# A change to a kernel

A Trainium2 kernel in raw Bass for eight cores. Each change is traced through the code before it is run; then its result is given, and at the end why.

## The inputs

From the reference program:

~~~python
kernel_name = 'mk_hybrid_d1_jaxref_1024_317c5b'
~~~

The reference program's inputs, by name, type and shape, before any split over the cores:

~~~text
L0_attn_a_x: float32 [8, 2048, 1024]
L0_attn_a_q_proj_weight: float32 [1024, 1024]
L0_attn_a_k_proj_weight: float32 [1024, 1024]
L0_attn_a_v_proj_weight: float32 [1024, 1024]
L0_attn_a_o_proj_weight: float32 [1024, 1024]
L0_attn_b_Wq: float32 [1024, 1024]
L0_attn_b_Wv: float32 [1024, 1024]
L0_attn_b_Wg: float32 [1024, 1024]
L0_attn_b_Wo: float32 [1024, 1024]
L0_attn_b_beta: float32 [16]
L0_attn_b_ln_gamma: float32 [1024]
L0_attn_b_ln_beta: float32 [1024]
L0_ffn_gw1: float32 [256, 1024]
L0_ffn_gb1: float32 [256]
L0_ffn_gw2: float32 [8, 256]
L0_ffn_gb2: float32 [8]
L0_ffn_qWm: float32 [1024, 1024]
L0_ffn_qU: float32 [8, 1024, 16]
L0_ffn_qS: float32 [8, 16]
L0_ffn_qV: float32 [8, 16, 1024]
L0_ffn_qb: float32 [1024]
L0_ffn_kWm: float32 [1024, 1024]
L0_ffn_kU: float32 [8, 1024, 16]
L0_ffn_kS: float32 [8, 16]
L0_ffn_kV: float32 [8, 16, 1024]
L0_ffn_kb: float32 [1024]
L0_ffn_vWm: float32 [1024, 1024]
L0_ffn_vU: float32 [8, 1024, 16]
L0_ffn_vS: float32 [8, 16]
L0_ffn_vV: float32 [8, 16, 1024]
L0_ffn_vb: float32 [1024]
L0_ffn_oWm: float32 [1024, 1024]
L0_ffn_oU: float32 [8, 1024, 16]
L0_ffn_oS: float32 [8, 16]
L0_ffn_oV: float32 [8, 16, 1024]
L0_ffn_ob: float32 [1024]
~~~

## The kernel

This version passes the check below. Parts that the changes do not touch are left out, as marked.

~~~python
import numpy as np
import ml_dtypes
import concourse.bass as bass
import concourse.mybir as mybir
from concourse.bass_utils import run_bass_kernel_spmd
F32 = mybir.dt.float32
BF16 = mybir.dt.bfloat16
AF = mybir.ActivationFunctionType
ALU = mybir.AluOpType
AX = mybir.AxisListType
D = 1024
T = 2048
ND = 8
NT = 16
NP = 8
DH = 64
CH = 512
EPS = 1e-5
ASCALE = float(DH) ** -0.5
NRING = 6
FFN = ("f1", "f2")
class Grp:
    def __init__(self, kind, L, args, n, w, by="v"):
        self.kind, self.L, self.args = kind, L, args
        self.n, self.w, self.by = n, w, by
        self.f = self.rel = self.bank = None
        self.before = None
class Cyc:
    def __init__(self, g, tk, last):
        self.g, self.tk, self.last = g, tk, last
        self.tiles = []
        self.pv = self.dn = None
class Att:
    def __init__(self, L, h, p, n):
        self.L, self.h, self.p = L, h, p
        self.n = n
        self.gi = None
class Plan:
    def __init__(self):
        self.steps = []
        self.at = {}
        self.nf = self.nv = self.na = 0
        self.nt = self.ncy = self.nd = self.ng = 0
        self.tick = 0
        self.later = []
        self.banks = [7]
        self.turn = 0
        self.bank_user = {}
        self.cnt = {}
        self.raws = {}
        self.norms = []
    def step(self, *a):
        self.steps.append(a)
    def count(self, name, key=None, n=1):
        self.cnt[name] = self.cnt.get(name, 0) + n
        if key is not None:
            self.at[key] = self.cnt[name]
        return self.cnt[name]
    def delay(self, d, key, *a):
        self.later.append((self.tick + d, key, a))
    def flush(self, upto=None, key=None):
        keep = []
        for due, k, a in self.later:
            if (upto is not None and due <= upto) or (key is not None and k == key):
                self.special(a)
            else:
                keep.append((due, k, a))
        self.later = keep
    def special(self, a):
        if a[0] == "neg":
            self.count("neg", ("neg",) + a[1:])
        elif a[0] == "rs":
            self.count("rs", ("rs",) + a[1:])
        elif a[0] == "ln2":
            self.count("ln2", ("ln2",) + a[1:])
        self.step(*a)
    def advance(self):
        self.tick += 1
        self.flush(upto=self.tick)
    def begin(self, grp):
        bank = self.banks[self.turn % len(self.banks)]
        self.turn += 1
        grp.bank = bank
        grp.before = self.bank_user.get(bank)
        self.bank_user[bank] = grp
        self.nf += 1
        grp.f = self.nf
        self.at[("f", grp.kind, grp.L) + grp.args] = grp.f
    def atoms(self, grp, i0, i1):
        if i0 == 0:
            if grp.kind == "T":
                self.flush(key=("ln", grp.L, grp.args[0]))
            self.begin(grp)
        self.step("F", grp, i0, i1)
        if i1 == grp.n:
            if grp.by == "v":
                self.nv += 1
                grp.rel = self.nv
                self.at[("v", grp.kind, grp.L) + grp.args] = grp.rel
            else:
                self.na += 1
                grp.rel = self.na
                self.at[("a", grp.kind, grp.L) + grp.args] = grp.rel
            self.step("fe", grp)
            self.after(grp)
    def after(self, grp):
        L, k, a = grp.L, grp.kind, grp.args
# ... lines 108 to 111 left out
            self.count("sq", ("sqq", L) + a)
            self.step("sq", L, "Q", a[0], a[1], a[2])
        elif k == "NQ":
            self.delay(1, ("neg", L) + a, "neg", L, a[0], a[1])
        elif k == "O" and a[1] == 1:
            t = a[0]
            self.step("xs", L, t)
# ... lines 119 to 133 left out
        elif k in ("EK", "EQ", "EO") and a[-1] == 1:
            self.raw_next(L, grp.rel)
    def raw_next(self, L, rel):
        if self.raws[L]:
            self.step("rl", L, self.raws[L].pop(0), rel)
    def xl(self, L, t):
        if L in FFN:
            self.count("ob", ("ob", L, t))
        self.step("xl", L, t)
    def norm(self, L, t):
        self.count("ln1", ("ln1", L, t))
        self.step("ln1", L, t)
        self.delay(1, ("ln", L, t), "rs", L, t)
        self.delay(2, ("ln", L, t), "ln2", L, t)
    def dense(self, items):
        for it in items:
            if isinstance(it, Grp):
                self.atoms(it, 0, it.n)
                self.advance()
            else:
                self.do(it)
    def do(self, st):
        self.step(*st)
    def snap(self):
        return (self.nf, self.nv, self.na)
def build_plan():
    P = Plan()
    def o_items(L, tiles, by="v"):
        out = []
        for i, t in enumerate(tiles):
            if t == 0:
                out += [("xl", L, x) for x in range(3)]
            out += [Grp("O", L, (t, 0), ND, 1.0), Grp("O", L, (t, 1), ND, 1.0)]
            if L != "f2" and i > 0:
                out.append(Grp("T", L, (tiles[i - 1],), ND, 0.35, by))
        if L != "f2":
            out.append(Grp("T", L, (tiles[-1],), ND, 0.35, by))
        return out
    def kq_items(L, h, p, k_ch):
        out = []
        if L in FFN:
            if k_ch:
                out += [Grp("EK", L, (p, i), 4, 0.35) for i in range(2)]
            out += [Grp("EQ", L, (h, p, i), 4, 0.35) for i in range(2)]
        elif (h, p) != (1, NP - 1):
            nx = (h, p + 1) if p + 1 < NP else (1, 0)
            out += [("wl", L, "K") + nx, ("wl", L, "Q") + nx]
        ks = [Grp("K", L, (p, ch), ND, 1.0) for ch in k_ch]
        qs = [Grp("Q", L, (h, p, cl), ND, 1.0) for cl in range(2)]
        nk = [Grp("NK", L, (p, ch // 2), 2, 1.0) for ch in k_ch[::2]]
        nq = Grp("NQ", L, (h, p), 2, 1.0)
        for g in nk + [nq]:
            P.at[("nid", g.kind, L) + g.args] = len(P.norms)
            P.norms.append(g)
        if len(ks) == 4:
            out += ks[:3] + [nk[0], ks[3], qs[0], nk[1], qs[1], nq]
        elif len(ks) == 2:
            out += ks + [qs[0], nk[0], qs[1], nq]
        else:
            out += qs + [nq]
        return out
    def do(st):
        if st[0] == "xl":
            P.xl(st[1], st[2])
        elif st[0] == "wl":
            P.count("wl" + st[2], st)
            P.step("wl", st)
        else:
            P.step(*st)
    P.do = do
    def attention(L, h, jobs):
        P.banks, P.turn = [7], 0
# ... lines 206 to 232 left out
        for items, by in jobs:
# ... lines 234 to 236 left out
                 for k in range(len(cyc))]
        done_w = 0.0
        credit = 0.0
        qi, ai = 0, 0
        def fill(k, must):
            nonlocal qi, ai, done_w, credit
            while qi < len(queue):
                it, by, early = queue[qi]
                if not isinstance(it, Grp):
                    P.do(it)
                    qi += 1
                    continue
                if credit <= 0 and not must:
                    return
                if it.kind == "Q" and k < early:
                    return
                a1 = it.n if must else min(it.n, ai + max(1, int(credit / it.w + 0.999)))
                P.atoms(it, ai, a1)
                credit -= (a1 - ai) * it.w
                done_w += (a1 - ai) * it.w
                ai = a1
                if ai == it.n:
                    qi, ai = qi + 1, 0
                    return
        pend = []
        def close(c):
            P.step("PV", c)
            pend.append(c)
            if len(pend) == 2 or c.last:
                P.nd += 1
                for x in pend:
                    x.dn = P.nd
                P.step("D", list(pend))
                pend.clear()
            if c.last:
                P.step("ge", c.g, c)
                P.count("cx", ("cx", L, h, c.g.p))
                P.step("gn", c.g)
        for k, c in enumerate(cyc):
            P.step("S", c)
            P.step("E", c)
# ... lines 278 to 296 left out
                fill(k, True)
            P.advance()
        close(cyc[-1])
        while qi < len(queue):
            fill(len(cyc), True)
    P.banks, P.turn = [7, 0, 1, 2, 3], 0
    do(("wl", "a", "V", 0, 0))
# ... lines 304 to 307 left out
    def do_x(st):
        if st[0] == "norm":
            P.norm("x", st[1])
        else:
            do(st)
    P.do = do_x
    items = [("norm", 0)]
# ... lines 315 to 318 left out
    P.flush(upto=P.tick + 5)
    jobs = []
# ... lines 321 to 330 left out
    P.flush(upto=P.tick + 5)
    jobs = []
# ... lines 333 to 337 left out
    P.flush(upto=P.tick + 5)
    def tail(L):
        P.banks, P.turn = [7, 0, 1, 2, 3], 0
        P.step("att_off", P.nt, P.nv)
        P.dense(o_items(L, list(range(8, NT)), "a"))
        P.flush(upto=P.tick + 5)
    def ffn(L):
        seq = [x for p in range(NP) for x in (("K", 0, p), ("Q", 0, p))] + [("Q", 1, 0)]
        for p in range(1, NP):
            seq.append(("Q", 1, p))
            if p <= 4:
                seq += [("O", 2 * p - 2), ("O", 2 * p - 1)]
        P.raws[L] = seq
        P.step("f_load", L, P.ncy, P.nd)
        P.count("lr", ("lr", L))
        P.count("gl", ("gl", L))
        for key in ("Uv", "Uk", "Uq", ("V", 0), ("V", 1), ("V", 2)):
            P.step("rl", L, key, 0)
        if L == "f1":
            tail("a")
        else:
            b_tail()
        P.count("gate", ("gate", L))
        P.step("gate", L, P.nv, P.na, P.ng)
        for key in (("V", 3), ("V", 4), ("V", 5)):
            P.step("rl", L, key, 0)
        items = []
        for blk in range(ND):
            items += [Grp("EV", L, (blk, j), 1, 1.0) for j in range(2)]
        for m in range(NT):
            items += [Grp("V", L, (m, j), ND, 1.0) for j in range(2)]
        items += kq_items(L, 0, 0, (0, 1, 2, 3))
        P.dense(items)
        P.flush(upto=P.tick + 5)
        jobs = []
        for p in range(1, NP):
            jobs.append((kq_items(L, 0, p, (0, 1, 2, 3)), p))
        jobs.append((kq_items(L, 1, 0, ()), NP))
        attention(L, 0, jobs)
        P.flush(upto=P.tick + 5)
        jobs = []
        P.count("ol", ("ol", L))
        P.step("o_load", L)
        eo = []
        for blk in range(ND):
            eo.append([Grp("EO", L, (blk, j), 1, 1.0) for j in range(2)])
        for p in range(1, NP):
            its = kq_items(L, 1, p, ())
            if p <= 4:
                its += eo[2 * p - 2] + eo[2 * p - 1]
            jobs.append((its, p))
        jobs.append((o_items(L, list(range(8))), NP))
        attention(L, 1, jobs)
        P.flush(upto=P.tick + 5)
# ... lines 392 to 395 left out
        P.banks, P.turn = [7, 0, 1, 2, 3, 4, 5, 6], 0
# ... lines 397 to 420 left out
    def b_tail():
        P.dense(o_items("b", list(range(12, NT)), "a"))
        P.flush(upto=P.tick + 5)
# ... lines 424 to 428 left out
def _mk_consts():
    identb = np.eye(128, dtype=np.float32).astype(ml_dtypes.bfloat16)
    ones = np.ones((128, 128), dtype=ml_dtypes.bfloat16)
    p = np.arange(128)[:, None]
    f = np.arange(128)[None, :]
    tri = (f >= p).astype(np.float32)
    tri2 = np.concatenate([tri, tri], axis=1).astype(ml_dtypes.bfloat16)
    selp = np.zeros((128, 8), dtype=np.float32)
    for q in range(128):
        selp[q, q // 16] = 1.0
    return dict(IDENTB=identb, ONES=ones, TRI=tri2, SELP=selp)
ARENA = {"x": ("XB", None), "a": ("XA", "XB"), "f1": ("XB", "XA"),
         "b": ("XA", "XB"), "f2": ("XB", "XA")}
NEXT = {"x": "a", "a": "f1", "f1": "b", "b": "f2"}
SRC = {"x": "xin", "a": "xin", "f1": "Xs", "b": "Xs", "f2": "Xs"}
DST = {"a": "Xs", "f1": "Xs", "b": "Xs", "f2": "y"}
class Eng:
    def __init__(self, eng):
        self.e = eng
        self.seen = {}
    def wait_ge(self, sem, v):
        if v and v > self.seen.get(sem.name, 0):
            self.seen[sem.name] = v
            self.e.wait_ge(sem, v)
def build_program():
    nc = bass.Bass("TRN2", target_bir_lowering=False)
    P = build_plan()
    at = P.at
    dr = {}
    def din(name, shape, dtype=F32):
        dr[name] = nc.dram_tensor(name, shape, dtype, kind="ExternalInput")
# ... lines 460 to 483 left out
    dr["y"] = nc.dram_tensor("y", [T, D], F32, kind="ExternalOutput")
    dr["Xs"] = nc.dram_tensor("Xs", [T, D], F32, kind="Internal")
    def sb(name, shape, dt):
        return nc.alloc_sbuf_tensor(name, shape, dt)
    XA = sb("XA", [128, 16384], BF16)
    XB = sb("XB", [128, 16384], BF16)
    KT = sb("KT", [128, 16384], BF16)
    VT = sb("VT", [128, 16384], BF16)
    W1 = sb("W1", [128, 8192], BF16)
    ARE = {"XA": XA, "XB": XB}
    IDENTB = sb("IDENTBs", [128, 128], BF16)
    ONES = sb("ONESs", [128, 128], BF16)
    TRI = sb("TRIs", [128, 256], BF16)
    SELP = sb("SELPs", [128, 8], F32)
    CST = sb("CST", [128, 64], F32)
    FBQ, FBK = CST[:, 0:8], CST[:, 8:16]
    GB1, GB2 = CST[:, 16:18], CST[:, 18:26]
    FS = CST[:, 26:30]
    BETA, GAM, BET = CST[:, 30:38], CST[:, 38:46], CST[:, 46:54]
    EPSC = CST[:, 54:55]
    GW2 = sb("GW2s", [128, 16], F32)
    LAM = sb("LAM", [128, 8], F32)
    NGAM = sb("NGAM", [128, 8], F32)
    CAR = sb("CAR", [128, 8], F32)
    SM = sb("SM", [128, 96], F32)
    NEGC = sb("NEGC", [128, 16], F32)
    KMX = sb("KMX", [128, 32], F32)
    PRT = sb("PRT", [128, 128], F32)
    STT = [sb(f"STT{i}", [128, 12], F32) for i in range(2)]
    MV = [sb(f"MV{i}", [128, 2], F32) for i in range(2)]
    RSD = [sb(f"RSD{i}", [128, 2], F32) for i in range(2)]
    MISC = sb("MISC", [128, 29 * 1024], BF16)
    mo = [0]
    def misc(n):
        a = MISC[:, mo[0]:mo[0] + n]
        mo[0] += n
        return a
    RING = [misc(1024) for _ in range(NRING)]
    QT = [misc(1024) for _ in range(2)]
    KS = misc(1024)
    QS = misc(1024)
    RAWB = [misc(2048) for _ in range(2)]
    RAW = [a.bitcast(F32) for a in RAWB]
    LVT = {x: misc(1024) for x in "kqv"}
    LU = {x: misc(1024) for x in "kqv"}
    LVT["o"], LU["o"] = LVT["v"], LU["v"]
    SQ = misc(2048)
    DN = misc(1024).bitcast(F32)
    PVF = [misc(1024).bitcast(F32) for _ in range(2)]
    RB = [misc(1024).bitcast(F32) for _ in range(2)]
    OB = misc(2048).bitcast(F32)
# ... lines 535 to 537 left out
    VB = MISC[:, 4096:6144].bitcast(F32)
    YB = [[MISC[:, i * 4096 + d * 512:i * 4096 + (d + 1) * 512] for d in range(ND)]
          for i in range(2)]
    YQ = [MISC[:, 8192 + d * 512:8192 + (d + 1) * 512] for d in range(ND)]
    ST = [MISC[:, 12288 + i * 1024:12288 + (i + 1) * 1024].bitcast(F32) for i in range(2)]
    BM = [MISC[:, 14336 + i * 1024:14336 + (i + 1) * 1024].bitcast(F32) for i in range(4)]
    Z1 = [MISC[:, 18432 + i * 1024:18432 + (i + 1) * 1024].bitcast(F32) for i in range(2)]
    GT = [[VT[:, 8192 + i * 4096 + d * 512:8192 + i * 4096 + (d + 1) * 512]
           for d in range(ND)] for i in range(2)]
    BW = {"bv": KT[:, 0:8192], "bq": KT[:, 8192:16384], "bg": VT[:, 0:8192]}
    PSD = [nc.alloc_psum_tensor(f"psd{i}", [128, 1024], F32) for i in range(2)]
    PSX = [nc.alloc_psum_tensor(f"psx{i}", [128, 512], F32) for i in range(4)]
    BK = [PSD[0][:, 0:512], PSD[0][:, 512:1024], PSD[1][:, 0:512], PSD[1][:, 512:1024],
          PSX[0][:], PSX[1][:], PSX[2][:], PSX[3][:]]
    PVB = [BK[4], BK[5]]
    DENB = BK[6]
    def xcol(name, dt, t0, n):
        o = (t0 // 1024) * 8192 + dt * 1024 + t0 % 1024
        return ARE[name][:, o:o + n]
    def xt(L, dt, t0, n):
        return xcol(ARENA[L][0], dt, t0, n)
    def ctx(L, dt, t0, n):
        return xcol(ARENA[L][1], dt, t0, n)
    def xo(L, t):
        base = (8192 if L == "x" else 0) + (t % 3) * 2048
        return ARE[ARENA[L][0]][:, base:base + 2048].bitcast(F32)
    def xn(L, t):
        base = (8192 if L == "x" else 0) + 6144 + (t % 2) * 1024
        return ARE[ARENA[L][0]][:, base:base + 1024]
    sem = nc.alloc_semaphore
    sSC, sPV, sDN, sFL = sem("t_score"), sem("t_pv"), sem("t_den"), sem("t_grp")
    aEX, aNG, aRS, aGE, aYQ, aGT, aBS = (sem("s_exp"), sem("s_neg"), sem("s_rstd"), sem("s_grp"),
                                         sem("s_ysq"), sem("s_gate"), sem("s_bst"))
    vFE, vGE, vCX, vLN, vXN, vPR, vGT, vBS, vBA, vSF = (
        sem("v_grp"), sem("v_pvout"), sem("v_ctx"), sem("v_stat"), sem("v_xn"), sem("v_pool"),
# ... lines 573 to 575 left out
    dXS = [sem(f"d_xs{i}") for i in range(3)]
    dRW = [sem(f"d_raw{i}") for i in range(6)]
    dWL = {"V": sem("d_wv"), "O": sem("d_wo"), "K": [sem("d_wk0"), sem("d_wk1")],
           "Q": [sem("d_wq0"), sem("d_wq1")]}
    dCO, dLR, dOL, dGL = sem("d_const"), sem("d_lr"), sem("d_ol"), sem("d_gl")
    dBW = [sem(f"d_bw{d}") for d in range(ND)]
    sGA = sem("t_gate")
    aLM = sem("s_lam")
    aSF = sem("s_self")
    consts = [(IDENTB[:], "IDENTB"), (ONES[:], "ONES"), (TRI[:], "TRI"), (SELP[:], "SELP"),
              (FBQ, "fbq"), (FBK, "fbk"), (GB1, "gb1"), (GB2, "gb2"), (FS, "fS"),
              (BETA, "bbeta"), (GAM, "bgam"), (BET, "bbet"), (GW2[:], "gw2"), (OB, "fbo")]
    dv = {}
    n = {"xl": [0] * 3, "xs": [0] * 3}
    for st in P.steps:
        if st[0] == "xl":
# ... lines 592 to 604 left out
    for st in P.steps:
# ... lines 606 to 616 left out
    def rawplace(L, s_):
        if s_ < 2:
            return RAW[s_]
        o = 8192 + (s_ - 2) * 2048
        return ARE[ARENA[L][1]][:, o:o + 2048].bitcast(F32)
    def raw(key):
        return rawplace(key[0], rawslot[key])
    NGV, NGA = 16, 3
    def gate_v(L, n_):
        return (at[("gate", L)] - 1) * NGV + n_
    with nc.Block("main") as blk:
        @blk.tensor
        def _(t_):
# ... lines 630 to 632 left out
            def operands(g):
# ... lines 634 to 639 left out
                if k in ("V", "K", "Q", "bv", "bq", "bg"):
# ... lines 641 to 643 left out
                    for tt in range(hi + 1):
                        if ("v", "T", prev, tt) in at:
                            t.wait_ge(vFE, at[("v", "T", prev, tt)])
                        else:
                            t.wait_ge(aGE, at[("a", "T", prev, tt)])
                if k == "V":
                    if L == "a":
                        t.wait_ge(dWL["V"], 16)
                    else:
                        t.wait_ge(vFE, at[("v", "EV", L, 7, 1)])
                elif k in ("K", "Q"):
                    if L in FFN:
# ... lines 656 to 673 left out
                elif k == "O":
# ... lines 675 to 678 left out
                    else:
# ... lines 680 to 682 left out
                        else:
                            t.wait_ge(vFE, at[("v", "EO", L, 7, 1)])
                elif k == "T":
                    t.wait_ge(vXN, at[("ln2", L, a[0])])
                elif k == "bs":
                    if a[1] == 0:
                        t.wait_ge(vFE, at[("v", "bq", "b", a[0], 7)])
                    else:
                        t.wait_ge(aYQ, 8 * a[0] + 8)
# ... lines 692 to 734 left out
                    c, w = a
                    src = YB[c % 2][i] if w == 0 else YQ[i]
                    return mm(o, ONES[:], src, start=st, stop=sp)
            t.wait_ge(dCO, 16 * 14)
            for st in P.steps:
                if st[0] == "F":
                    g = st[1]
# ... lines 742 to 804 left out
                elif st[0] == "gate":
                    L = st[1]
# ... lines 807 to 823 left out
        def _(s_):
            s = Eng(s_)
            gates = [0]
            nself = [0]
            s.wait_ge(dCO, 16 * 14)
            for st in P.steps:
                if st[0] == "E":
                    c = st[1]
                    g = c.g
                    s.wait_ge(aNG, at[("neg", g.L, g.h, g.p)])
                    sc = ASCALE if g.L == "a" else 1.0
                    col = (g.gi - 1) % 16
                    for (cl, q0, _, ti) in c.tiles:
# ... lines 837 to 842 left out
                        r = RING[(ti - 1) % NRING].rearrange("p (a n) -> p a n", a=2)[:, :, q0:CH]
                        s_.activation(r, pd, AF.Exp, bias=NEGC[:, col:col + 1],
                                      scale=sc).then_inc(aEX, 1)
                elif st[0] == "neg":
                    _, L, h, p = st
                    sc = ASCALE if L == "a" else 1.0
                    gi = at[("att", L, h, p)]
                    col = (gi - 1) % 16
                    s.wait_ge(vFE, at[("v", "NQ", L, h, p)])
                    s_.activation(NEGC[:, col:col + 1], KMX[:, 16 + col:17 + col], AF.Ln).then_inc(aSF, 1)
                    nself[0] += 1
                    s.wait_ge(aSF, nself[0])
                    s_.activation(NEGC[:, col:col + 1], NEGC[:, col:col + 1], AF.Exp,
                                  scale=0.5).then_inc(aSF, 1)
                    nself[0] += 1
                    s.wait_ge(aSF, nself[0])
                    s_.mul(NEGC[:, col:col + 1], NEGC[:, col:col + 1], -sc).then_inc(aNG, 1)
                elif st[0] == "rs":
                    _, L, tt = st
                    s.wait_ge(vLN, at[("ln1", L, tt)])
                    s_.activation(RSD[tt % 2][:, 0:1], MV[tt % 2][:, 1:2], AF.Ln,
                                  bias=EPSC).then_inc(aSF, 1)
                    nself[0] += 1
                    s.wait_ge(aSF, nself[0])
                    s_.activation(RSD[tt % 2][:, 1:2], RSD[tt % 2][:, 0:1], AF.Exp,
                                  scale=-0.5).then_inc(aRS, 1)
                elif st[0] == "fe" and st[1].by == "a":
                    g = st[1]
                    L, a = g.L, g.args
# ... lines 872 to 899 left out
                elif st[0] == "gate":
                    L = st[1]
# ... lines 902 to 909 left out
        def _(v_):
            v = Eng(v_)
            nself = [0]
            gates = [0]
            car_at = {}
            def chain(ins):
                nself[0] += 1
                ins.then_inc(vSF, 1)
            def join():
                v.wait_ge(vSF, nself[0])
            chain(v_.memset(EPSC, EPS))
            v.wait_ge(dCO, 16 * 14)
            chain(v_.tensor_scalar(NGAM[:], GAM, -1.0, None, ALU.mult))
            for st in P.steps:
                if st[0] == "fe" and st[1].by == "v":
                    g = st[1]
                    L, a, k, o = g.L, g.args, g.kind, BK[g.bank]
                    v.wait_ge(sFL, g.f)
# ... lines 928 to 958 left out
                    elif k == "NQ":
                        h, p = a
                        col = 16 + (at[("att", L, h, p)] - 1) % 16
                        chain(v_.reduce_max(KMX[:, 14:15], o, AX.X))
                        join()
                        v.wait_ge(vFE, g.rel - 1)
                        ins = v_.tensor_mul(KMX[:, col:col + 1], KMX[:, 14:15], KMX[:, p:p + 1])
                    elif k in ("EV", "EO"):
                        b, j = a
                        key = (L, ("V" if k == "EV" else "O", b))
# ... lines 969 to 1015 left out
                elif st[0] == "ge":
# ... lines 1017 to 1021 left out
                    v_.tensor_copy(PVF[1], PVB[1])
                    v_.tensor_copy(DN, DENB).then_inc(vGE, 1)
                elif st[0] == "gn":
                    g = st[1]
                    v.wait_ge(vGE, g.gi)
                    chain(v_.reciprocal(DN, DN))
                    join()
                    for cl in range(2):
                        for q in range(4):
                            q0 = 64 * cl + 32 * (q // 2)
                            ins = v_.tensor_copy(RB[cl][32 * q:32 * q + 32, :], DN[q0:q0 + 32, :])
                    chain(ins)
                    join()
                    if g.L in FFN and g.h == 0 and g.p == 0:
                        for tt in (13, 14, 15):
                            v.wait_ge(dXS[tt % 3], dv[("xs", "a" if g.L == "f1" else "b", tt)])
                    for cl in range(2):
                        ins = v_.tensor_mul(ctx(g.L, g.p, g.h * 1024 + cl * CH, CH), PVF[cl], RB[cl])
                    ins.then_inc(vCX, 1)
                elif st[0] == "ln1":
                    _, L, tt = st
                    if L == "x":
                        v.wait_ge(dXL[tt % 3], dv[("xl", L, tt)])
                    else:
                        v.wait_ge(vFE, at[("v", "O", L, tt, 1)])
# ... lines 1047 to 1050 left out
                    join()
                    v_.bn_aggr(MV[tt % 2][:], STT[tt % 2][:]).then_inc(vLN, 1)
                elif st[0] == "ln2":
                    _, L, tt = st
                    v.wait_ge(vLN, at[("ln1", L, tt)])
                    v.wait_ge(aRS, at[("rs", L, tt)])
                    if ("f", "T", L, tt - 2) in at:
                        v.wait_ge(sFL, at[("f", "T", L, tt - 2)])
                    v_.tensor_scalar(xn(L, tt), xo(L, tt), MV[tt % 2][:, 0:1], RSD[tt % 2][:, 1:2],
                                     ALU.subtract, ALU.mult).then_inc(vXN, 1)
                elif st[0] == "pr":
                    _, L, tt = st
# ... lines 1063 to 1093 left out
                elif st[0] == "gate":
                    L = st[1]
                    base = gates[0] * NGV
                    nv_ = [base]
                    def gi_(ins):
                        nv_[0] += 1
                        ins.then_inc(vGT, 1)
                    def gj():
                        v.wait_ge(vGT, nv_[0])
# ... lines 1103 to 1130 left out
                elif st[0] == "o_load" and st[1] in FFN:
                    L = st[1]
                    key = (L, "Uo")
                    v.wait_ge(dRW[rawslot[key]], rawval[key])
                    v.wait_ge(sFL, at[("f", "EV", L, 7, 1)])
                    v_.tensor_scalar(LU["o"], raw(key), SM[:, 63:64], None, ALU.mult).then_inc(vGT, 1)
        @blk.gpsimd
        def _(g_):
            g = Eng(g_)
            for st in P.steps:
                if st[0] == "wl":
                    _, L, x, h, p = st[1]
                    if x == "V":
                        g_.dma_start(W1[:].rearrange("q (i j) -> q i j", i=ND),
# ... lines 1145 to 1162 left out
                elif st[0] == "sq":
# ... lines 1164 to 1176 left out
                    o = (nid % 2) * 1024 + i * CH
                    g_.tensor_mul(SQ[:, o:o + CH], src, src).then_inc(gSQ, 1)
                elif st[0] == "mk":
                    for (cl, s0, m, ti) in st[1].tiles:
                        if m:
                            g.wait_ge(aEX, ti)
                            r = RING[(ti - 1) % NRING].rearrange("p (a n) -> p a n", a=2)[:, :, s0:s0 + 128]
                            g_.tensor_mul(r, r, TRI[:].rearrange("p (a n) -> p a n", a=2)
                                          ).then_inc(gMK, 1)
                elif st[0] == "xl" and st[1] in FFN:
                    _, L, tt = st
                    g.wait_ge(dXL[tt % 3], dv[("xl", L, tt)])
                    g_.tensor_add(xo(L, tt), xo(L, tt), OB).then_inc(gOB, 1)
                elif st[0] == "f_load":
                    L = st[1]
# ... lines 1192 to 1195 left out
                elif st[0] == "o_load" and st[1] in FFN:
                    L = st[1]
# ... lines 1198 to 1204 left out
                elif st[0] == "b_load":
                    g.wait_ge(sPV, st[1])
                    g.wait_ge(sDN, st[2])
                    for d in range(ND):
                        for x in ("bv", "bq", "bg"):
                            g_.dma_start(BW[x][:, d * 1024:(d + 1) * 1024],
                                         dr["bW" + x[1]][d]).then_inc(dBW[d], 16)
        @blk.sync
        def _(p_):
            p = Eng(p_)
            for dst, name in consts:
                p_.dma_start(dst, dr[name][:]).then_inc(dCO, 16)
            for st in P.steps:
                if st[0] == "xl":
                    _, L, tt = st
                    if L == "x":
                        if tt >= 3:
                            p.wait_ge(vXN, at[("ln2", L, tt - 3)])
                    else:
                        p.wait_ge(sFL, at[("f", "bg", "b", 1, 7)] if L == "b" else at[("base", L)])
                        if tt >= 3:
                            p.wait_ge(dXS[tt % 3], dv[("xs", L, tt - 3)])
                            if L != "f2":
                                p.wait_ge(vXN, at[("ln2", L, tt - 3)])
                        if L != "a":
                            before = {"f1": "a", "b": "f1", "f2": "b"}[L]
                            p.wait_ge(dXS[tt % 3], dv[("xs", before, tt)])
                    p_.dma_start(xo(L, tt), dr[SRC[L]][tt * 128:(tt + 1) * 128, :]
                                 ).then_inc(dXL[tt % 3], 16)
                elif st[0] == "xs":
                    _, L, tt = st
                    p.wait_ge(vFE, at[("v", "O", L, tt, 1)])
                    p_.dma_start(dr[DST[L]][tt * 128:(tt + 1) * 128, :], xo(L, tt)
                                 ).then_inc(dXS[tt % 3], 16)
                elif st[0] == "f_load":
                    L = st[1]
                    p.wait_ge(sPV, st[2])
                    p.wait_ge(sDN, st[3])
                    p.wait_ge(sFL, at[("f", "Q", "a", 1, NP - 1, 1)])
                    if L == "f2":
                        p.wait_ge(vBA, at[("ba", 3, 7)])
                    p_.dma_start(GW1, dr["gw1"][:]).then_inc(dGL, 16)
                    p_.dma_start(VB, dr["fbv"][:]).then_inc(dGL, 16)
                elif st[0] == "rl":
                    _, L, key, rel = st
                    if key in (("V", 3), ("V", 4), ("V", 5)):
                        p.wait_ge(vGT, gate_v(L, 10 + key[1]))
                    p.wait_ge(vFE, rel)
                    if key[0] == "U":
                        src = dr["f" + key][:]
                    elif key[0] == "V":
                        src = dr["fWv"][key[1] * 128:(key[1] + 1) * 128, :]
                    elif key[0] == "O":
                        src = dr["fWo"][key[1] * 128:(key[1] + 1) * 128, :]
                    else:
                        src = dr["fW" + key[0].lower()][key[2]]
                    s_ = rawslot[(L, key)]
                    p_.dma_start(rawplace(L, s_), src).then_inc(dRW[s_], 16)
            for i in range(3):
                p.wait_ge(dXS[i], xs_end[i])
    return nc
def host_inputs(inp):
    c = np.ascontiguousarray
    def a(name):
        return np.asarray(inp[name], dtype=np.float32)
    def slices(w):
        return c(w.reshape(8, 128, 8, 128).transpose(0, 3, 2, 1).reshape(8, 128, 1024))
# ... lines 1272 to 1289 left out
    d["fbv"] = c(np.tile(a("L0_ffn_vb").reshape(1, D), (128, 1)))
    d["fbo"] = c(np.tile(a("L0_ffn_ob").reshape(1, D), (128, 1)))
# ... lines 1292 to 1294 left out
    d["gb2"] = c(np.tile(a("L0_ffn_gb2").reshape(1, 8), (128, 1)))
# ... lines 1296 to 1299 left out
def kernel(**inp):
    shared = host_inputs(inp)
    x = np.asarray(inp["L0_attn_a_x"])
    nc = build_program()
    in_maps = []
    for b in range(8):
        m = dict(shared)
        m["xin"] = np.ascontiguousarray(x[b])
        in_maps.append(m)
    res = run_bass_kernel_spmd(nc, in_maps, core_ids=list(range(8)))
    out = np.stack([np.asarray(r["y"]) for r in res.results], axis=0)
    return np.ascontiguousarray(out.astype(np.float32))
~~~

## The check

Each version is built for the chip and then run in the instruction-level simulator with its race detector on. The run must end, and the outputs must be finite and agree with the reference within bounds. A version can fail by a data race, a semaphore race, a deadlock, NaN or inf, wrong values, a read of memory that it has not written, or a refusal by the build. The simulator fills memory that was never written with NaN and refuses most reads of bytes that still belong to an earlier tile. The race detector takes semaphore waits and drains, with what follows from them, as order. Queue order serves between TensorE's matmuls and transposes, except in the row-tile case below; on another engine it does not order a compute instruction's write after an earlier compute instruction's read, whatever the distance. It also counts as data races, when nothing orders them, two engines on one PSUM bank and 32-partition quadrant, reads included; two matmuls from different row tiles of one tiling mode into one bank and quadrant; and two Pool instructions in which different Q7 cores both read or both write the same 16 partitions, the cores being counted from each operand's start partition. A wait on an engine's compute instruction covers its earlier compute instructions. Most reads of SBUF or PSUM bytes last written under another tensor's name are refused, padding included.

## Change 1, to the kernel above

~~~diff
--- before.py
+++ after.py
@@ -20,9 +20,9 @@
 NRING = 6
 FFN = ("f1", "f2")
 class Grp:
-    def __init__(self, kind, L, args, n, w, by="v"):
+    def __init__(self, kind, L, args, n, w, by="v", gap=0):
         self.kind, self.L, self.args = kind, L, args
-        self.n, self.w, self.by = n, w, by
+        self.n, self.w, self.by, self.gap = n, w, by, gap
         self.f = self.rel = self.bank = None
         self.before = None
 class Cyc:
@@ -67,9 +67,7 @@
                 keep.append((due, k, a))
         self.later = keep
     def special(self, a):
-        if a[0] == "neg":
-            self.count("neg", ("neg",) + a[1:])
-        elif a[0] == "rs":
+        if a[0] == "rs":
             self.count("rs", ("rs",) + a[1:])
         elif a[0] == "ln2":
             self.count("ln2", ("ln2",) + a[1:])
@@ -112,7 +110,8 @@
             self.count("sq", ("sqq", L) + a)
             self.step("sq", L, "Q", a[0], a[1], a[2])
         elif k == "NQ":
-            self.delay(1, ("neg", L) + a, "neg", L, a[0], a[1])
+            self.count("neg", ("neg", L) + a)
+            self.step("neg", L, a[0], a[1], grp)
         elif k == "O" and a[1] == 1:
             t = a[0]
             self.step("xs", L, t)
@@ -169,28 +168,31 @@
         if L != "f2":
             out.append(Grp("T", L, (tiles[-1],), ND, 0.35, by))
         return out
-    def kq_items(L, h, p, k_ch):
+    def kq_items(L, h, p, k_ch, extra=()):
         out = []
+        ek, eq = [], []
         if L in FFN:
-            if k_ch:
-                out += [Grp("EK", L, (p, i), 4, 0.35) for i in range(2)]
-            out += [Grp("EQ", L, (h, p, i), 4, 0.35) for i in range(2)]
+            if k_ch and p + 1 < NP:
+                ek = [Grp("EK", L, (p + 1, i), 4, 0.35) for i in range(2)]
+            nh, np_ = (h, p + 1) if p + 1 < NP else (h + 1, 0)
+            if nh < 2:
+                eq = [Grp("EQ", L, (nh, np_, i), 4, 0.35) for i in range(2)]
         elif (h, p) != (1, NP - 1):
             nx = (h, p + 1) if p + 1 < NP else (1, 0)
             out += [("wl", L, "K") + nx, ("wl", L, "Q") + nx]
         ks = [Grp("K", L, (p, ch), ND, 1.0) for ch in k_ch]
         qs = [Grp("Q", L, (h, p, cl), ND, 1.0) for cl in range(2)]
-        nk = [Grp("NK", L, (p, ch // 2), 2, 1.0) for ch in k_ch[::2]]
-        nq = Grp("NQ", L, (h, p), 2, 1.0)
+        nk = [Grp("NK", L, (p, ch // 2), 2, 1.0, gap=2) for ch in k_ch[::2]]
+        nq = Grp("NQ", L, (h, p), 2, 1.0, gap=2)
         for g in nk + [nq]:
             P.at[("nid", g.kind, L) + g.args] = len(P.norms)
             P.norms.append(g)
         if len(ks) == 4:
-            out += ks[:3] + [nk[0], ks[3], qs[0], nk[1], qs[1], nq]
+            out += ks[:3] + [nk[0], ks[3]] + ek + [qs[0], nk[1], qs[1]] + eq + [nq]
         elif len(ks) == 2:
             out += ks + [qs[0], nk[0], qs[1], nq]
         else:
-            out += qs + [nq]
+            out += qs + eq + list(extra) + [nq]
         return out
     def do(st):
         if st[0] == "xl":
@@ -237,9 +239,9 @@
                  for k in range(len(cyc))]
         done_w = 0.0
         credit = 0.0
-        qi, ai = 0, 0
+        qi, ai, done_k = 0, 0, -9
         def fill(k, must):
-            nonlocal qi, ai, done_w, credit
+            nonlocal qi, ai, done_w, credit, done_k
             while qi < len(queue):
                 it, by, early = queue[qi]
                 if not isinstance(it, Grp):
@@ -250,13 +252,15 @@
                     return
                 if it.kind == "Q" and k < early:
                     return
+                if ai == 0 and k < done_k + it.gap and not must:
+                    return
                 a1 = it.n if must else min(it.n, ai + max(1, int(credit / it.w + 0.999)))
                 P.atoms(it, ai, a1)
                 credit -= (a1 - ai) * it.w
                 done_w += (a1 - ai) * it.w
                 ai = a1
                 if ai == it.n:
-                    qi, ai = qi + 1, 0
+                    qi, ai, done_k = qi + 1, 0, k
                     return
         pend = []
         def close(c):
@@ -269,9 +273,11 @@
                 P.step("D", list(pend))
                 pend.clear()
             if c.last:
+                P.flush(key="gn")
                 P.step("ge", c.g, c)
                 P.count("cx", ("cx", L, h, c.g.p))
-                P.step("gn", c.g)
+                for i in range(10):
+                    P.delay(1 + i * min(c.g.n - 2, 10) // 10, "gn", "gn", c.g, i)
         for k, c in enumerate(cyc):
             P.step("S", c)
             P.step("E", c)
@@ -297,6 +303,7 @@
                 fill(k, True)
             P.advance()
         close(cyc[-1])
+        P.flush(key="gn")
         while qi < len(queue):
             fill(len(cyc), True)
     P.banks, P.turn = [7, 0, 1, 2, 3], 0
@@ -342,9 +349,10 @@
         P.dense(o_items(L, list(range(8, NT)), "a"))
         P.flush(upto=P.tick + 5)
     def ffn(L):
-        seq = [x for p in range(NP) for x in (("K", 0, p), ("Q", 0, p))] + [("Q", 1, 0)]
+        seq = [x for p in range(NP) for x in (("K", 0, p), ("Q", 0, p))] + [("Q", 1, 0), ("Q", 1, 1)]
         for p in range(1, NP):
-            seq.append(("Q", 1, p))
+            if p + 1 < NP:
+                seq.append(("Q", 1, p + 1))
             if p <= 4:
                 seq += [("O", 2 * p - 2), ("O", 2 * p - 1)]
         P.raws[L] = seq
@@ -364,6 +372,8 @@
         items = []
         for blk in range(ND):
             items += [Grp("EV", L, (blk, j), 1, 1.0) for j in range(2)]
+        items += [Grp("EK", L, (0, i), 4, 0.35) for i in range(2)]
+        items += [Grp("EQ", L, (0, 0, i), 4, 0.35) for i in range(2)]
         for m in range(NT):
             items += [Grp("V", L, (m, j), ND, 1.0) for j in range(2)]
         items += kq_items(L, 0, 0, (0, 1, 2, 3))
@@ -382,10 +392,7 @@
         for blk in range(ND):
             eo.append([Grp("EO", L, (blk, j), 1, 1.0) for j in range(2)])
         for p in range(1, NP):
-            its = kq_items(L, 1, p, ())
-            if p <= 4:
-                its += eo[2 * p - 2] + eo[2 * p - 1]
-            jobs.append((its, p))
+            jobs.append((kq_items(L, 1, p, (), eo[2 * p - 2] + eo[2 * p - 1] if p <= 4 else ()), p))
         jobs.append((o_items(L, list(range(8))), NP))
         attention(L, 1, jobs)
         P.flush(upto=P.tick + 5)
@@ -506,6 +513,7 @@
     NGAM = sb("NGAM", [128, 8], F32)
     CAR = sb("CAR", [128, 8], F32)
     SM = sb("SM", [128, 96], F32)
+    PWR = sb("PWR", [128, 2], F32)
     NEGC = sb("NEGC", [128, 16], F32)
     KMX = sb("KMX", [128, 32], F32)
     PRT = sb("PRT", [128, 128], F32)
@@ -566,7 +574,7 @@
         return ARE[ARENA[L][0]][:, base:base + 1024]
     sem = nc.alloc_semaphore
     sSC, sPV, sDN, sFL = sem("t_score"), sem("t_pv"), sem("t_den"), sem("t_grp")
-    aEX, aNG, aRS, aGE, aYQ, aGT, aBS = (sem("s_exp"), sem("s_neg"), sem("s_rstd"), sem("s_grp"),
+    aEX, aGE, aYQ, aGT, aBS = (sem("s_exp"), sem("s_grp"),
                                          sem("s_ysq"), sem("s_gate"), sem("s_bst"))
     vFE, vGE, vCX, vLN, vXN, vPR, vGT, vBS, vBA, vSF = (
         sem("v_grp"), sem("v_pvout"), sem("v_ctx"), sem("v_stat"), sem("v_xn"), sem("v_pool"),
@@ -578,13 +586,16 @@
     dWL = {"V": sem("d_wv"), "O": sem("d_wo"), "K": [sem("d_wk0"), sem("d_wk1")],
            "Q": [sem("d_wq0"), sem("d_wq1")]}
     dCO, dLR, dOL, dGL = sem("d_const"), sem("d_lr"), sem("d_ol"), sem("d_gl")
+    dID = sem("d_ident")
     dBW = [sem(f"d_bw{d}") for d in range(ND)]
     sGA = sem("t_gate")
+    gNG, gRS, gSF = sem("g_guard"), sem("g_rstd"), sem("g_self")
     aLM = sem("s_lam")
     aSF = sem("s_self")
-    consts = [(IDENTB[:], "IDENTB"), (ONES[:], "ONES"), (TRI[:], "TRI"), (SELP[:], "SELP"),
+    consts = [(ONES[:], "ONES"), (TRI[:], "TRI"), (SELP[:], "SELP"),
               (FBQ, "fbq"), (FBK, "fbk"), (GB1, "gb1"), (GB2, "gb2"), (FS, "fS"),
               (BETA, "bbeta"), (GAM, "bgam"), (BET, "bbet"), (GW2[:], "gw2"), (OB, "fbo")]
+    NCO = 16 * len(consts)
     dv = {}
     n = {"xl": [0] * 3, "xs": [0] * 3}
     for st in P.steps:
@@ -646,6 +657,8 @@
                             t.wait_ge(vFE, at[("v", "T", prev, tt)])
                         else:
                             t.wait_ge(aGE, at[("a", "T", prev, tt)])
+                if k in ("NK", "NQ", "bs"):
+                    t.wait_ge(dCO, NCO)
                 if k == "V":
                     if L == "a":
                         t.wait_ge(dWL["V"], 16)
@@ -683,6 +696,7 @@
                         else:
                             t.wait_ge(vFE, at[("v", "EO", L, 7, 1)])
                 elif k == "T":
+                    t.wait_ge(dID, 16)
                     t.wait_ge(vXN, at[("ln2", L, a[0])])
                 elif k == "bs":
                     if a[1] == 0:
@@ -735,7 +749,6 @@
                     c, w = a
                     src = YB[c % 2][i] if w == 0 else YQ[i]
                     return mm(o, ONES[:], src, start=st, stop=sp)
-            t.wait_ge(dCO, 16 * 14)
             for st in P.steps:
                 if st[0] == "F":
                     g = st[1]
@@ -825,12 +838,15 @@
             s = Eng(s_)
             gates = [0]
             nself = [0]
-            s.wait_ge(dCO, 16 * 14)
+            s_.dma_start(IDENTB[:], dr["IDENTB"][:]).then_inc(dID, 16)
+            for dst, name in consts:
+                s_.dma_start(dst, dr[name][:]).then_inc(dCO, 16)
+            s.wait_ge(dCO, NCO)
             for st in P.steps:
                 if st[0] == "E":
                     c = st[1]
                     g = c.g
-                    s.wait_ge(aNG, at[("neg", g.L, g.h, g.p)])
+                    s.wait_ge(gNG, at[("neg", g.L, g.h, g.p)])
                     sc = ASCALE if g.L == "a" else 1.0
                     col = (g.gi - 1) % 16
                     for (cl, q0, _, ti) in c.tiles:
@@ -843,29 +859,6 @@
                         r = RING[(ti - 1) % NRING].rearrange("p (a n) -> p a n", a=2)[:, :, q0:CH]
                         s_.activation(r, pd, AF.Exp, bias=NEGC[:, col:col + 1],
                                       scale=sc).then_inc(aEX, 1)
-                elif st[0] == "neg":
-                    _, L, h, p = st
-                    sc = ASCALE if L == "a" else 1.0
-                    gi = at[("att", L, h, p)]
-                    col = (gi - 1) % 16
-                    s.wait_ge(vFE, at[("v", "NQ", L, h, p)])
-                    s_.activation(NEGC[:, col:col + 1], KMX[:, 16 + col:17 + col], AF.Ln).then_inc(aSF, 1)
-                    nself[0] += 1
-                    s.wait_ge(aSF, nself[0])
-                    s_.activation(NEGC[:, col:col + 1], NEGC[:, col:col + 1], AF.Exp,
-                                  scale=0.5).then_inc(aSF, 1)
-                    nself[0] += 1
-                    s.wait_ge(aSF, nself[0])
-                    s_.mul(NEGC[:, col:col + 1], NEGC[:, col:col + 1], -sc).then_inc(aNG, 1)
-                elif st[0] == "rs":
-                    _, L, tt = st
-                    s.wait_ge(vLN, at[("ln1", L, tt)])
-                    s_.activation(RSD[tt % 2][:, 0:1], MV[tt % 2][:, 1:2], AF.Ln,
-                                  bias=EPSC).then_inc(aSF, 1)
-                    nself[0] += 1
-                    s.wait_ge(aSF, nself[0])
-                    s_.activation(RSD[tt % 2][:, 1:2], RSD[tt % 2][:, 0:1], AF.Exp,
-                                  scale=-0.5).then_inc(aRS, 1)
                 elif st[0] == "fe" and st[1].by == "a":
                     g = st[1]
                     L, a = g.L, g.args
@@ -912,15 +905,18 @@
             nself = [0]
             gates = [0]
             car_at = {}
+            gn_at = {}
             def chain(ins):
                 nself[0] += 1
                 ins.then_inc(vSF, 1)
             def join():
                 v.wait_ge(vSF, nself[0])
             chain(v_.memset(EPSC, EPS))
-            v.wait_ge(dCO, 16 * 14)
-            chain(v_.tensor_scalar(NGAM[:], GAM, -1.0, None, ALU.mult))
             for st in P.steps:
+                if st[0] == "att_on":
+                    v.wait_ge(dCO, NCO)
+                elif st[0] == "b_begin":
+                    chain(v_.tensor_scalar(NGAM[:], GAM, -1.0, None, ALU.mult))
                 if st[0] == "fe" and st[1].by == "v":
                     g = st[1]
                     L, a, k, o = g.L, g.args, g.kind, BK[g.bank]
@@ -959,10 +955,7 @@
                     elif k == "NQ":
                         h, p = a
                         col = 16 + (at[("att", L, h, p)] - 1) % 16
-                        chain(v_.reduce_max(KMX[:, 14:15], o, AX.X))
-                        join()
-                        v.wait_ge(vFE, g.rel - 1)
-                        ins = v_.tensor_mul(KMX[:, col:col + 1], KMX[:, 14:15], KMX[:, p:p + 1])
+                        ins = v_.reduce_max(KMX[:, col:col + 1], o, AX.X)
                     elif k in ("EV", "EO"):
                         b, j = a
                         key = (L, ("V" if k == "EV" else "O", b))
@@ -1022,22 +1015,29 @@
                     v_.tensor_copy(PVF[1], PVB[1])
                     v_.tensor_copy(DN, DENB).then_inc(vGE, 1)
                 elif st[0] == "gn":
-                    g = st[1]
-                    v.wait_ge(vGE, g.gi)
-                    chain(v_.reciprocal(DN, DN))
-                    join()
-                    for cl in range(2):
-                        for q in range(4):
+                    g, i = st[1], st[2]
+                    if i < 4:
+                        v.wait_ge(vGE, g.gi)
+                        d = DN[:, i * 128:(i + 1) * 128]
+                        chain(v_.reciprocal(d, d))
+                        gn_at[i] = nself[0]
+                    elif i < 8:
+                        v.wait_ge(vSF, gn_at[3])
+                        cl = (i - 4) // 2
+                        for q in range(2 * (i % 2), 2 * (i % 2) + 2):
                             q0 = 64 * cl + 32 * (q // 2)
                             ins = v_.tensor_copy(RB[cl][32 * q:32 * q + 32, :], DN[q0:q0 + 32, :])
-                    chain(ins)
-                    join()
-                    if g.L in FFN and g.h == 0 and g.p == 0:
-                        for tt in (13, 14, 15):
-                            v.wait_ge(dXS[tt % 3], dv[("xs", "a" if g.L == "f1" else "b", tt)])
-                    for cl in range(2):
+                        chain(ins)
+                        gn_at[i] = nself[0]
+                    else:
+                        cl = i - 8
+                        v.wait_ge(vSF, gn_at[5 + 2 * cl])
+                        if g.L in FFN and g.h == 0 and g.p == 0:
+                            for tt in (13, 14, 15):
+                                v.wait_ge(dXS[tt % 3], dv[("xs", "a" if g.L == "f1" else "b", tt)])
                         ins = v_.tensor_mul(ctx(g.L, g.p, g.h * 1024 + cl * CH, CH), PVF[cl], RB[cl])
-                    ins.then_inc(vCX, 1)
+                        if cl == 1:
+                            ins.then_inc(vCX, 1)
                 elif st[0] == "ln1":
                     _, L, tt = st
                     if L == "x":
@@ -1053,10 +1053,10 @@
                 elif st[0] == "ln2":
                     _, L, tt = st
                     v.wait_ge(vLN, at[("ln1", L, tt)])
-                    v.wait_ge(aRS, at[("rs", L, tt)])
+                    v.wait_ge(gRS, at[("rs", L, tt)])
                     if ("f", "T", L, tt - 2) in at:
                         v.wait_ge(sFL, at[("f", "T", L, tt - 2)])
-                    v_.tensor_scalar(xn(L, tt), xo(L, tt), MV[tt % 2][:, 0:1], RSD[tt % 2][:, 1:2],
+                    v_.tensor_scalar(xn(L, tt), xo(L, tt), MV[tt % 2][:, 0:1], RSD[tt % 2][:, 0:1],
                                      ALU.subtract, ALU.mult).then_inc(vXN, 1)
                 elif st[0] == "pr":
                     _, L, tt = st
@@ -1137,7 +1137,34 @@
         @blk.gpsimd
         def _(g_):
             g = Eng(g_)
+            n_self = 2
+            g_.memset(PWR[:, 0:1], -0.5).then_inc(gSF, 1)
+            g_.memset(PWR[:, 1:2], 0.5).then_inc(gSF, 1)
+            g.wait_ge(gSF, n_self)
             for st in P.steps:
+                if st[0] == "rs":
+                    _, L, tt = st
+                    g.wait_ge(vLN, at[("ln1", L, tt)])
+                    n_self += 1
+                    g_.tensor_scalar(RSD[tt % 2][:, 0:1], MV[tt % 2][:, 1:2], EPS, None,
+                                     ALU.add).then_inc(gSF, 1)
+                    g.wait_ge(gSF, n_self)
+                    g_.tensor_tensor(RSD[tt % 2][:, 0:1], RSD[tt % 2][:, 0:1], PWR[:, 0:1],
+                                     ALU.pow).then_inc(gRS, 1)
+                elif st[0] == "neg":
+                    _, L, h, q, grp = st
+                    col = (at[("att", L, h, q)] - 1) % 16
+                    g.wait_ge(vFE, grp.rel)
+                    n_self += 1
+                    g_.tensor_mul(NEGC[:, col:col + 1], KMX[:, 16 + col:17 + col], KMX[:, q:q + 1]
+                                  ).then_inc(gSF, 1)
+                    g.wait_ge(gSF, n_self)
+                    n_self += 1
+                    g_.tensor_tensor(NEGC[:, col:col + 1], NEGC[:, col:col + 1], PWR[:, 1:2],
+                                     ALU.pow).then_inc(gSF, 1)
+                    g.wait_ge(gSF, n_self)
+                    g_.tensor_scalar(NEGC[:, col:col + 1], NEGC[:, col:col + 1],
+                                     -ASCALE if L == "a" else -1.0, None, ALU.mult).then_inc(gNG, 1)
                 if st[0] == "wl":
                     _, L, x, h, p = st[1]
                     if x == "V":
@@ -1177,6 +1204,7 @@
                     o = (nid % 2) * 1024 + i * CH
                     g_.tensor_mul(SQ[:, o:o + CH], src, src).then_inc(gSQ, 1)
                 elif st[0] == "mk":
+                    g.wait_ge(dCO, NCO)
                     for (cl, s0, m, ti) in st[1].tiles:
                         if m:
                             g.wait_ge(aEX, ti)
@@ -1185,6 +1213,7 @@
                                           ).then_inc(gMK, 1)
                 elif st[0] == "xl" and st[1] in FFN:
                     _, L, tt = st
+                    g.wait_ge(dCO, NCO)
                     g.wait_ge(dXL[tt % 3], dv[("xl", L, tt)])
                     g_.tensor_add(xo(L, tt), xo(L, tt), OB).then_inc(gOB, 1)
                 elif st[0] == "f_load":
@@ -1212,8 +1241,6 @@
         @blk.sync
         def _(p_):
             p = Eng(p_)
-            for dst, name in consts:
-                p_.dma_start(dst, dr[name][:]).then_inc(dCO, 16)
             for st in P.steps:
                 if st[0] == "xl":
                     _, L, tt = st
~~~

### Trace

1. The diff, in order.
- `Grp` gains `gap`. `special` drops "neg"; an NQ evacuation now emits `neg` at once, carrying its group.
- `kq_items`: EK/EQ for the next pair are placed after the current K/Q groups (buffers KS, QS, raw slots). EO goes before NQ, and NK/NQ get `gap=2`.
- `fill` honours `gap`. `close` splits `gn` into ten delayed pieces (DN, RB, PVF, ctx).
- `seq` is reordered; EK/EQ of pair 0 move before V.
- `PWR` [128,2] F32 is added. `aNG`, `aRS` go; `dID`, `gNG`, `gRS`, `gSF` come.
- Constants are issued from ScalarE, IDENTB on its own semaphore; the start-of-queue `dCO` waits become later ones.
- `neg` and `rs` move from ScalarE to Pool with `ALU.pow`. NQ writes its maximum straight into KMX. NGAM moves to "b_begin".

2. Does raw-load order match consumption?
- `seq` is K00,Q00,…,K07,Q07,Q10,Q11, then per p: Q(1,p+1), O(2p-2), O(2p-1).
- Consumption starts EK0,EQ00 in the dense list. `kq_items(L,0,0)` then gives EK1,EQ01. A middle trip p=3 gives EK4,EQ04. p=7 gives no EK and EQ(1,0).
- The job (1,0) gives EQ(1,1). In h=1, p=1 gives EQ(1,2),EO0,EO1; p=4 gives EQ(1,5),EO6,EO7; p=6 gives EQ(1,7); p=7 gives none.
- The count is 8 K + 16 Q + 8 O = 32 on both sides. The slot assignment is left out, but the orders agree entry by entry.

3. Does early EK or EQ overwrite KS or QS under a reader? EK(p+1) follows `ks[3]` and EQ follows `qs[1]`. The evacuation begins with `v.wait_ge(sFL, g.f)`, and matmuls complete in program order, so the K or Q readers are done. In the dense list EK(0) follows EV(7,1); V3..V5 raw loads wait for gate values 13..15, so the gate's late values precede it.

4. Split `gn`.
- Pieces 0..3 take 128 columns each, 0:512 in all, after `vGE`. Piece 4 waits `gn_at[3]`.
- Pieces 4 to 7 give (cl,q) = (0;0,1),(0;2,3),(1;0,1),(1;2,3), the same eight copies.
- Piece 8 waits `gn_at[5]`, piece 9 `gn_at[7]`; only piece 9 increments `vCX`, one per attention as `count("cx")` says.
- Delays are nondecreasing in i and `flush` keeps insertion order. Could the next `ge` overwrite DN early? `P.flush(key="gn")` stands before it, and a second flush after the final `close` puts every piece before the following O groups. The waits at the head of `ge` are left out. Since piece 9 is the last compute instruction of the set, one `vCX` still covers every DN, RB and PVF read.

5. New Pool arithmetic.
- Two memsets, then `gSF>=2`. The first `rs` takes n_self to 3, increments once, waits 3. A `neg` adds two increments, each with its own wait. Every wait equals the running total from one engine, so no other increment can meet it.
- `gRS` and `gNG` rise once per step, in the order in which `count` ran.
- Values: (var+EPS)^-0.5 replaces exp(-0.5 ln); -sc·(kmax·qmax)^0.5 replaces the ln/exp/mul chain. `ln2` now reads column 0, where pow writes.
- Operands are [128,1] F32 in SBUF, no PSUM. Whether Pool accepts `pow` the Trainium skill does not say.

6. KMX and NEGC hazards. `neg` waits `grp.rel`, which covers NQ's `reduce_max` and the earlier NK write of `KMX[:, q]`. The removed `g.rel - 1` wait served the product that left VectorE. A rewrite of `NEGC[:, col]` or `KMX[:, 16 + col]` comes sixteen attentions later, one of `KMX[:, q]` about eight: gNG → Exp → aEX → TensorE → sFL → VectorE orders it. RSD and MV: `ln2` of tt-2 waits `gRS`, and `rs` of tt waits `vLN` of tt.

7. Constants. NCO = 16·13 = 208, matching thirteen DMAs; IDENTB has `dID`, waited in T. ONES is first read by NK/NQ, behind `dCO`; the D steps follow. TRI and OB reads on Pool wait. VectorE waits at "att_on", NGAM is formed at "b_begin"; the emitters of those two steps, and NGAM's readers, lie in parts left out (attention, b_layer). FFN bias readers come after the first attention.

8. Can Pool block itself? In the FFN layers Pool's `xl` step waits `dXL`, and SP issues tile tt ≥ 3 only after `vXN` of `ln2` tt-3. That `ln2` now waits `gRS`, raised by Pool's own `rs` of tt-3. `rs` is emitted one tick after `norm`. If `xl` t+3 were emitted directly after `norm` of t, Pool would wait for an instruction behind itself. The emission of `xl` for tiles 3 and up is in the partly left out `after`; emission after T would be safe, because `atoms` flushes the "ln" key first. The printed lines settle neither.

9. Deadlock elsewhere: `neg` is emitted after NQ's `fe`, and its Pool-made inputs (`sq`, `mk`) stand earlier in the plan. `must` bypasses `gap`, so no item is stranded. ScalarE's opening `dCO` wait depends only on its own DMAs.

10. Space: arenas and W1 147456, MISC 59392, the printed small tensors 2688, PWR 8: 209544 bytes per partition before padding, against about 212992.

11. Weighing. No certain fault appears in the printed lines. The riskiest point is step 8: a hang if the unseen `xl` emission precedes `rs`. Behind it come the legality of Pool `pow` and the unseen NGAM readers. The riskiest new access that is visible is Pool reading `KMX[:, q]`, closed by `g.wait_ge(vFE, grp.rel)`. The forecast is a pass with moderate confidence, a hang being the chief alternative.

Verdict before the run: it passes the check (chance of passing: 60 in 100).

### Result

The version passed the check. It also gave the right result on a Trainium2 chip.

## Why change 1 passed

A near version was refused by the build:

~~~text
AssertionError: tensor_scalar on nc.gpsimd: op0=add and op1=pow must each be one of bypass, add, subtract, mult, max, min, is_equal, is_gt, is_ge, is_le, is_lt, the Pool engine's TENSOR_SCALAR op set (neuron-cc: NCC_IXCG966 "Instruction engine check failed (Pool)"; a bit-vector op pair is a Vector-engine-only form there, NCC_IBIR766). not_equal and the bit-vector ops run on nc.vector.tensor_scalar; divide, pow, mod and abs_max on neither engine's tensor_scalar
  line 1317, in kernel: nc = build_program()
  line 1136, in build_program: @blk.gpsimd
  line 1143, in _: g_.tensor_scalar(RSD[tt % 2][:, 0:1], MV[tt % 2][:, 1:2], EPS, -0.5,
~~~

From that version to this one:

~~~diff
--- before.py
+++ after.py
@@ -514,4 +514,5 @@
     CAR = sb("CAR", [128, 8], F32)
     SM = sb("SM", [128, 96], F32)
+    PWR = sb("PWR", [128, 2], F32)
     NEGC = sb("NEGC", [128, 16], F32)
     KMX = sb("KMX", [128, 32], F32)
@@ -1137,18 +1138,30 @@
         def _(g_):
             g = Eng(g_)
+            n_self = 2
+            g_.memset(PWR[:, 0:1], -0.5).then_inc(gSF, 1)
+            g_.memset(PWR[:, 1:2], 0.5).then_inc(gSF, 1)
+            g.wait_ge(gSF, n_self)
             for st in P.steps:
                 if st[0] == "rs":
                     _, L, tt = st
                     g.wait_ge(vLN, at[("ln1", L, tt)])
-                    g_.tensor_scalar(RSD[tt % 2][:, 0:1], MV[tt % 2][:, 1:2], EPS, -0.5,
-                                     ALU.add, ALU.pow).then_inc(gRS, 1)
+                    n_self += 1
+                    g_.tensor_scalar(RSD[tt % 2][:, 0:1], MV[tt % 2][:, 1:2], EPS, None,
+                                     ALU.add).then_inc(gSF, 1)
+                    g.wait_ge(gSF, n_self)
+                    g_.tensor_tensor(RSD[tt % 2][:, 0:1], RSD[tt % 2][:, 0:1], PWR[:, 0:1],
+                                     ALU.pow).then_inc(gRS, 1)
                 elif st[0] == "neg":
                     _, L, h, q, grp = st
-                    n_ = at[("neg", L, h, q)]
                     col = (at[("att", L, h, q)] - 1) % 16
                     g.wait_ge(vFE, grp.rel)
-                    g_.tensor_scalar(NEGC[:, col:col + 1], KMX[:, 16 + col:17 + col], KMX[:, q:q + 1],
-                                     0.5, ALU.mult, ALU.pow).then_inc(gSF, 1)
-                    g.wait_ge(gSF, n_)
+                    n_self += 1
+                    g_.tensor_mul(NEGC[:, col:col + 1], KMX[:, 16 + col:17 + col], KMX[:, q:q + 1]
+                                  ).then_inc(gSF, 1)
+                    g.wait_ge(gSF, n_self)
+                    n_self += 1
+                    g_.tensor_tensor(NEGC[:, col:col + 1], NEGC[:, col:col + 1], PWR[:, 1:2],
+                                     ALU.pow).then_inc(gSF, 1)
+                    g.wait_ge(gSF, n_self)
                     g_.tensor_scalar(NEGC[:, col:col + 1], NEGC[:, col:col + 1],
                                      -ASCALE if L == "a" else -1.0, None, ALU.mult).then_inc(gNG, 1)
~~~

The easiest place to break was the move of the `rs` and `neg` arithmetic from ScalarE to Pool, where the power must be an op that Pool takes in that instruction form. The near version put it in `tensor_scalar`, `ALU.add, ALU.pow`, and the build refused it at `g_.tensor_scalar(RSD[tt % 2][:, 0:1], MV[tt % 2][:, 1:2], EPS, -0.5,`. The message states the rule: each op of a Pool `tensor_scalar` must come from a listed set, and pow is on neither engine's `tensor_scalar`.

This version keeps `tensor_scalar` for `ALU.add` and `ALU.mult`, both listed. It takes the power with `tensor_tensor` against `PWR[:, 0:1]` or `PWR[:, 1:2]`, filled with -0.5 and 0.5. That Pool accepts pow in `tensor_tensor` is shown by this version's pass, not by the message.

The split adds dependent Pool instructions. Each intermediate result raises `gSF`, and `g.wait_ge(gSF, n_self)` holds its reader until the total is reached: 2 after the memsets, one more per `rs`, two more per `neg`. All increments come from Pool. The near version's `neg` also had its pow in `tensor_scalar`, so by the same rule it would have been refused next (not run).

The trace in hindsight. The forecast was right. Step 5 decided it: its `gSF` counts and operand checks hold, but it left pow's legality open, "the Trainium skill does not say". The result settles that for `tensor_tensor`. It also settles step 8's possible Pool hang and step 7's NGAM doubt for this build; both rested on left-out lines, as did the head of `ge` in step 4 and the slot assignment in step 2. Recounted: 32 raw loads, 13 constants giving 208, eight RB copies.

Step 10's "the printed small tensors 2688" adds up: IDENTBs 256, ONESs 256, TRIs 512, SELPs 32, CST 256, GW2s 64, LAM, NGAM and CAR 96, SM 384, NEGC 64, KMX 128, PRT 512, STT 96, MV 16 and RSD 16 make 2688. Step 8 is false for `f2` in "SP issues tile tt ≥ 3 only after `vXN`": SP's `if L != "f2":` skips that wait there, so of the FFN layers the hang it describes could arise only in `f1`. Step 1 is false for ScalarE in "the start-of-queue `dCO` waits become later ones": ScalarE keeps `s.wait_ge(dCO, NCO)` ahead of its loop, and only the waits of TensorE and VectorE move.

To carry over. When arithmetic moves to Pool, check each ALU op against the set allowed for that instruction form: here pow is refused in `tensor_scalar` and accepted in `tensor_tensor`. Splitting a fused op then needs a wait or an explicit drain for each intermediate result.
